# A change to a kernel

A Trainium2 kernel in raw Bass. Each change is traced through the code before it is run; then its result is given, and at the end why.

## The inputs

From the reference program:

~~~python
kernel_name = 'mk_conv_seq_d2_conv_nhwc768_r2_0c302d'
_drawn_inputs = setup_inputs
def setup_inputs(seed: int=0):
    np.random.seed(seed)
    _w = jnp.asarray
    def _rec_inputs():
        import jax
        import jax.numpy as jnp
        _gk = jax.random.key(seed)
        x = -2.692e-05 + 0.9999 * jax.random.normal(jax.random.fold_in(_gk, 1), (4, 45, 90, 384), jnp.float32)
        return x
    x = _rec_inputs()
    def _L0_conv_setup():
        import jax, jax.numpy as jnp
        import numpy as np
        NUM_BLOCKS = 8
        BLOCK = 48
        FACTOR = 1
        LAM = 0.01
        FRAC = 1.0
        SCALE = 0.02
        def _softshrink(v, lam):
            return jnp.where(v > lam, v - lam, jnp.where(v < -lam, v + lam, 0.0))
        key = jax.random.key(seed)
        k1, k2, k3, k4, k5 = jax.random.split(key, 5)
        B, H, W, C = (4, 45, 90, 384)
        x = jax.random.normal(k1, (B, H, W, C), jnp.float32)
        w1 = SCALE * jax.random.normal(k2, (2, NUM_BLOCKS, BLOCK, BLOCK * FACTOR), jnp.float32)
        b1 = SCALE * jax.random.normal(k3, (2, NUM_BLOCKS, BLOCK * FACTOR), jnp.float32)
        w2 = SCALE * jax.random.normal(k4, (2, NUM_BLOCKS, BLOCK * FACTOR, BLOCK), jnp.float32)
        b2 = SCALE * jax.random.normal(k5, (2, NUM_BLOCKS, BLOCK), jnp.float32)
        return {'x': x, 'w1': w1, 'b1': b1, 'w2': w2, 'b2': b2}
    _L0_conv_all = _L0_conv_setup()
    _L0_conv_in = {k: v for k, v in _L0_conv_all.items() if k in ('w1', 'b1', 'w2', 'b2')}
    del _L0_conv_all
    def _L1_conv_setup():
        import jax, jax.numpy as jnp
        import numpy as np
        NUM_BLOCKS = 8
        SPARSITY = 0.01
        HARD_FRAC = 1.0
        HSF = 1
        SCALE = 0.02
        def _softshrink(v, lam):
            return jnp.sign(v) * jnp.maximum(jnp.abs(v) - lam, 0.0)
        key = jax.random.key(seed)
        ks = jax.random.split(key, 5)
        B, H, W, C = (4, 45, 90, 384)
        nb, bs = (NUM_BLOCKS, C // NUM_BLOCKS)
        x = jax.random.normal(ks[0], (B, H, W, C), jnp.float32)
        w1 = SCALE * jax.random.normal(ks[1], (2, nb, bs, bs * HSF), jnp.float32)
        b1 = SCALE * jax.random.normal(ks[2], (2, nb, bs * HSF), jnp.float32)
        w2 = SCALE * jax.random.normal(ks[3], (2, nb, bs * HSF, bs), jnp.float32)
        b2 = SCALE * jax.random.normal(ks[4], (2, nb, bs), jnp.float32)
        return {'x': x, 'w1': w1, 'b1': b1, 'w2': w2, 'b2': b2}
    _L1_conv_all = _L1_conv_setup()
    _L1_conv_in = {k: v for k, v in _L1_conv_all.items() if k in ('w1', 'b1', 'w2', 'b2')}
    del _L1_conv_all
    return {'x': x, 'L0_conv_w1': _L0_conv_in['w1'], 'L0_conv_b1': _L0_conv_in['b1'], 'L0_conv_w2': _L0_conv_in['w2'], 'L0_conv_b2': _L0_conv_in['b2'], 'L1_conv_w1': _L1_conv_in['w1'], 'L1_conv_b1': _L1_conv_in['b1'], 'L1_conv_w2': _L1_conv_in['w2'], 'L1_conv_b2': _L1_conv_in['b2']}
def setup_inputs(seed=0):
    import zlib
    import numpy as np
    out = dict(_drawn_inputs(seed))
    spreads = {}
    factors = {'L0_conv_w1': 8.0,
     'L0_conv_b1': 8.0,
     'L0_conv_w2': 8.0,
     'L0_conv_b2': 8.0,
     'L1_conv_w1': 4.64,
     'L1_conv_b1': 8.0,
     'L1_conv_w2': 3.845,
     'L1_conv_b2': 3.753}
    for name, (base, spread) in spreads.items():
        noise = np.random.default_rng([zlib.crc32(name.encode()), seed]).standard_normal(out[name].shape)
        drawn = base * np.exp(spread * noise) if base else spread * noise
        out[name] = jnp.asarray(drawn.astype(out[name].dtype))
    for name, factor in factors.items():
        out[name] = (out[name] * factor).astype(out[name].dtype)
    return out
~~~

## The kernel

This version passes the check below. Parts that the changes do not touch are left out, as marked.

~~~python
from contextlib import ExitStack
import numpy as np
import concourse.bass as bass
from concourse import mybir
F32 = mybir.dt.float32
F32R = mybir.dt.float32r
ALU = mybir.AluOpType
ACT = mybir.ActivationFunctionType
B, H, W, C = 4, 45, 90, 384
KW = (H // 2 + 1)
KWP = KW + 1
BS = 48
NBLK = C // BS
LAM = 0.01
HH = H // 2 + 1
T2 = 64
PR = T2 + H
SUBS = 2
ITERS = B // SUBS
STEPK = 4
STEPS = KWP // STEPK
NM = STEPK * H
HP = (H + 1) // 2
FCH = 2
NFC = -(-HP // FCH)
XCH = 9
NXC = H // XCH
def constants():
    w, kw = np.arange(W), np.arange(KWP)
    h, kh = np.arange(H), np.arange(H)
    norm = 1 / np.sqrt(H * W)
    live = (kw < KW)
    parts = {}
    def put(name, rows):
        full = np.zeros((128, rows.shape[1]))
        full[: rows.shape[0]] = rows
        parts[name] = full
    aw = 2 * np.pi * np.outer(w, kw) / W
    put("w_fwd", np.concatenate([np.cos(aw) * live, np.sin(aw) * live], 1))
    ah = 2 * np.pi * np.outer(h, kh) / H
    co, si = np.cos(ah) * norm, np.sin(ah) * norm
    pair = lambda a, b: np.stack([a, b], 1).reshape(2 * H, H)
    put("h_cas", pair(co + si, co - si))
    put("h_re", pair(co, -si))
    put("h_im", pair(-si, -co))
    ci, sn = -np.cos(ah.T) * norm, -np.sin(ah.T) * norm
    real = np.concatenate([ci[:, :HH], sn[:, :HH]], 1)
    up = np.zeros((PR, 2 * HH))
    up[T2:] = real
    put("u0_lo", real)
    put("u0_hi", up)
    both = np.zeros((PR, 2 * H))
    both[:H] = np.concatenate([ci, sn], 1)
    both[T2:] = np.concatenate([-sn, ci], 1)
    put("u1", both)
    for name, weight, sign in (("w_pos", live * 1.0, -1), ("w_neg", live * 1.0, 1), ("w_one", live * np.where(kw == 0, 1.0, 2.0), -1)):
        rows = np.stack([np.cos(aw.T) * weight[:, None], sign * np.sin(aw.T) * weight[:, None]], 1).reshape(2 * KWP, W)
        put(name, np.concatenate([rows, rows], 0))
    put("ident", np.eye(128))
    sign = np.ones((128, 1))
    sign[BS:2 * BS] = -1
    put("sign", sign)
    at, where = 0, {}
    for name, a in parts.items():
        where[name] = (at, a.shape[1])
        at += a.shape[1]
    return np.concatenate(list(parts.values()), 1).astype(np.float32), where
class Ring:
    def __init__(self, slots, uses):
        self.uses, self.total, self.count = uses, [0] * slots, {}
        for phase, (n, adds) in uses.items():
            for c, add in enumerate(adds):
                self.total[c % n] += add
                self.count[phase, c] = self.total[c % n]
    def slot(self, phase, c):
        return c % self.uses[phase][0]
    def landed(self, it, phase, c):
        return it * self.total[self.slot(phase, c)] + self.count[phase, c]
    def vacant(self, it, phase, c):
        before = self.count[phase, c] - self.uses[phase][1][c]
        return it * self.total[self.slot(phase, c)] + before if before else None
    def ended(self, it, phase):
        n, adds = self.uses[phase]
        last = {c % n: c for c in range(len(adds))}
        return [(k, self.landed(it, phase, c)) for k, c in last.items()]
def schedule():
    order = []
    def groups(kind, l, s):
        n = 4 if kind == "fwd" else 2
        return [(kind, l, s, tuple(range(j, min(j + n, HP)))) for j in range(0, HP, n)]
    def plain(gs):
        for g in gs:
            half[0] ^= 1
            order.append(g + (half[0],))
    half = [1]
    def middle(l, s, light, start, late=(), g0=None, j0=None):
        light = list(light)
        def gap(i, h):
            if (i, -h) >= start and light:
                order.append(light.pop(0) + (h,))
        for i in range(STEPS):
            order.append(("a", l, s, i))
            if i == 0 and j0:
                order.append(("j0",) + j0)
            gap(i, 1)
            order.append(("b", l, s, i))
            if i:
                order.append(("d", l, s, i - 1))
            order.append(("c", l, s, i))
            if i:
                order.append(("t", l, s, i - 1))
            gap(i, 0)
            if i:
                order.append(("e", l, s, i - 1))
        half[0] = 0
        plain(light + list(late))
        if g0:
            order.append(("g0",) + g0)
        order.extend((k, l, s, STEPS - 1) for k in "dte")
    plain(groups("fwd", 0, 0))
    order.append(("g0", 0, 0))
    middle(0, 0, groups("fwd", 0, 1), (0, -1), g0=(0, 1))
    middle(0, 1, groups("inv", 0, 0), (1, -1), groups("fwd", 1, 0), g0=(1, 0), j0=(0, 0))
    middle(1, 0, groups("inv", 0, 1), (0, 0), groups("fwd", 1, 1), g0=(1, 1), j0=(0, 1))
    middle(1, 1, groups("inv", 1, 0), (0, 0), j0=(1, 0))
# ... lines 126 to 128 left out
def spectral_layers(nc, x, l0_w1, l0_b1, l0_w2, l0_b2, l1_w1, l1_b1, l1_w2, l1_b2, const, out, where):
    ctx = ExitStack()
    with ctx:
        sb = lambda name, shape, dt=F32: ctx.enter_context(nc.sbuf_tensor(name, shape, dt))
        sem = lambda name: ctx.enter_context(nc.semaphore(name))
        scr_f = [nc.dram_tensor(f"scr_f{s}", (H, 2 * KWP, C), F32, kind="Internal").ap() for s in range(SUBS)]
        scr_i = [[nc.dram_tensor(f"scr_i{l}{s}", (2, 2 * KWP, (HH, H)[l], C), F32, kind="Internal").ap()
                  for s in range(SUBS)] for l in range(2)]
        img = [sb(f"img{s}", [128, H, C]) for s in range(SUBS)]
        cst = sb("cst", [128, const.shape[1]])
        K = {n: cst[:, a:a + m] for n, (a, m) in where.items()}
        iw_hi = {n: sb(f"{n}_hi", [128, W], F32R) for n in ("w_pos", "w_neg", "w_one")}
        iw_lo = {n: sb(f"{n}_lo", [128, W], F32R) for n in ("w_pos", "w_neg", "w_one")}
        w1 = [sb("w1_0", [2 * BS + 1, NBLK // 2, 2 * BS]), sb("w1_1", [2 * BS + 1, NBLK, 2 * BS])]
        w2 = [sb("w2_0", [2 * BS + 1, NBLK // 2, 2 * BS]), sb("w2_1", [2 * BS + 1, NBLK, 2 * BS])]
        fring = sb("fring", [128, 2, FCH, C])
        jring = sb("jring", [128, 2, 2, C], F32R)
        with nc.sbuf_tensor("grow", [128, STEPK, C], F32) as grow, nc.sbuf_tensor("z", [128, 2, 2 * C], F32) as z:
            pass
        jmore = sb("jmore", [128, 4, 2, C], F32R)
        zf = z[:, :, :].rearrange("p k (j c) -> p k j c", c=C)
        fslots = [fring[:, 0], fring[:, 1], zf[:, 0], zf[:, 1]]
        jslots = [jring[:, 0], jring[:, 1]] + [jmore[:, k] for k in range(4)]
        xt = sb("xt", [2 * BS + 1, NBLK, NM])
        o1 = sb("o1", [2 * BS + 1, NBLK, NM])
        clip = sb("clip", [112, 2, 2 * NM])
        ss = sb("ss", [112, 4, STEPK * 2, T2])
        spec = sb("spec", [128, STEPK, C])
        et = sb("et", [128, 2, 2, C], F32R)
        ps = ctx.enter_context(nc.psum_tensor("ps", [128, 8, 512], F32))
        c_ld, w_ld, w_ok = sem("const_loaded"), sem("weights_loaded"), sem("weights_ready")
        img_clr = [sem(f"img{s}_cleared") for s in range(SUBS)]
        grow_clr, jmore_clr = sem("grow_cleared"), sem("jmore_cleared")
        ps_clr, wfix = sem("psum_cleared"), sem("weights_cleared")
        x_ld = [[sem(f"x{s}_{k}_loaded") for k in range(NXC)] for s in range(SUBS)]
        x_first = [sem(f"x_first_{k}_loaded") for k in range(NXC)]
        y_st = [[sem(f"y{s}_{k}_stored") for k in range(NXC)] for s in range(SUBS)]
        fw_mm, fw_copy = sem("fw_product"), sem("fw_copied")
        f_st = [sem(f"f_slot{k}_stored") for k in range(4)]
        mid = []
        for l in range(2):
            m = {n: sem(f"l{l}_{n}") for n in ("a_mm", "b_mm", "c_mm", "d_mm", "t_mm", "e_mm", "a_act", "a_dve",
                                               "b_act", "b_dve", "c_act", "c_dve", "d_clip", "d_ss", "t_act", "t_dve",
                                               "e_hi", "e_lo", "g_ld")}
            m["e_st"] = [sem(f"l{l}_e_slot{k}_stored") for k in range(2)]
            mid.append(m)
        j_ld = [sem(f"j_slot{k}_loaded") for k in range(6)]
        iw_mm, iw_add = sem("iw_product"), sem("iw_added")
        f_adds = [32] * (NFC - 1) + [16]
        f_ring = Ring(4, {(0, 0): (4, f_adds), (0, 1): (2, f_adds), (1, 0): (4, f_adds), (1, 1): (4, f_adds)})
        JC = (-(-HH // 2), HP)
        j_ring = Ring(6, {(0, 0): (2, [16] * JC[0]), (0, 1): (2, [16] * JC[0]),
                          (1, 0): (2, [16] * JC[1]), (1, 1): (6, [16] * JC[1])})
        jobs_of = lambda l, c: min(2 * c + 2, HP) if l == 0 else c + 1
        order = schedule()
        def fw_count(it, l, s):
            return (it * 2 + l) * SUBS + s
        def mid_count(it, s, i):
            return (it * SUBS + s) * STEPS + i
        def inv_rows(l, j):
            if l == 0:
                return [j, H - j] if j else [0]
            return [2 * j, 2 * j + 1][: H - 2 * j]
        def dve_copy(dst, src):
            return nc.vector.tensor_copy(dst, src)
        def dve_relu(dst, src):
            return nc.vector.tensor_scalar(dst, src, 0.0, None, ALU.max)
        def dve_mid(dve, l, s, it):
            m, nb = mid[l], (2, 4)[l]
            def d_ss(n):
                for q in range(nb):
                    dve.wait_ge(m["d_clip"], n * nb + q + 1)
                    rows = (2 * BS, T2 + BS)[l]
                    for r in range(2):
                        part = slice(r * NM, (r + 1) * NM)
                        dst = ss[0:rows, 2 * q + r, 0:STEPK, 0:H] if l == 0 else ss[0:rows, q, r:2 * STEPK:2, 0:H]
                        last = nc.vector.scalar_tensor_tensor(
                            out=dst, in0=clip[0:rows, q, part].rearrange("p (k m) -> p k m", m=H), scalar=2 * LAM,
                            in1=ps[0:rows, 4 + q, part].rearrange("p (k m) -> p k m", m=H), op0=ALU.min, op1=ALU.subtract)
                    last.then_inc(m["d_ss"], 1)
            def e_lo(n):
                for q in range(nb):
                    dve.wait_ge(m["e_hi"], n * nb + q + 1)
                    rows = (T2 + 2 * HH, 2 * H)[l]
                    nc.vector.tensor_tensor(et[0:rows, q % 2, 1, :], ps[0:rows, 4 + q, 0:C],
                                            et[0:rows, q % 2, 0, :].bitcast(F32), ALU.subtract).then_inc(m["e_lo"], 1)
            def first(i):
                n = mid_count(it, s, i)
                for q in range(1, nb, 2):
                    a_copy(dve, dve_copy, l, n, q, "a_dve")
                for q in range(1, nb, 2):
                    b_copy(dve, dve_copy, l, n, q, "b_dve")
                for q in range(1, nb, 2):
                    c_relu(dve, dve_relu, l, n, q, "c_dve")
            def rest(i):
                n = mid_count(it, s, i)
                d_ss(n)
                for q in range(1, nb, 2):
                    t_copy(dve, dve_copy, l, n, q, "t_dve")
                e_lo(n)
            def both(i, second):
                n, o = mid_count(it, s, i), mid_count(it, s, i - 1)
                for q in range(1, nb, 2):
                    a_copy(dve, dve_copy, l, n, q, "a_dve")
                d_ss(o)
                for q in range(1, nb, 2):
                    b_copy(dve, dve_copy, l, n, q, "b_dve")
                for q in range(1, nb, 2):
                    t_copy(dve, dve_copy, l, o, q, "t_dve")
                for q in range(1, nb, 2):
                    c_relu(dve, dve_relu, l, n, q, "c_dve")
                e_lo(o)
            skewed(dve, first, rest, both)
        def copy_fwd(eng, it, l, s, j, half):
            ph, c = fw_count(it, l, s), j // FCH
            rows = T2 + 2 * KWP if 2 * j + 1 < H else 2 * KWP
            if f_ring.vacant(it, (l, s), c) is not None:
                eng.wait_ge(f_st[f_ring.slot((l, s), c)], f_ring.vacant(it, (l, s), c))
            eng.wait_ge(fw_mm, ph * HP + j + 1)
            dst, src = fslots[f_ring.slot((l, s), c)][0:rows, j % FCH, :], ps[0:rows, 4 * half + j % 4, 0:C]
            nc.scalar.activation(dst, src, ACT.Copy).then_inc(fw_copy, 1)
        def load_x(eng, b, s, k, loaded):
            eng.dma_start(img[s][0:W, k * XCH:(k + 1) * XCH, :],
                          x[b, k * XCH:(k + 1) * XCH].rearrange("h w c -> w h c")).then_inc(loaded, 16)
        def a_copy(eng, copy, l, n, q, done):
            nb = (2, 4)[l]
            eng.wait_ge(mid[l]["a_mm"], n * nb + q + 1)
            if l == 0:
                dst, src = z[0:PR, q, 0:C], ps[0:PR, q, 0:C]
            else:
                dst = z[0:PR, q // 2, :].rearrange("p (b r c) -> p b r c", r=2, c=BS)[:, :, q % 2, :]
                src = ps[0:PR, q, 0:C].rearrange("p (b c) -> p b c", c=BS)
            copy(dst, src).then_inc(mid[l][done], 1)
        def b_copy(eng, copy, l, n, q, done):
            nb = (2, 4)[l]
            eng.wait_ge(mid[l]["b_mm"], n * nb + q + 1)
            pair, b0, bank = (q, 0, 2 + q) if l == 0 else (q // 2, 4 * (q % 2), q)
            dst = xt[0:2 * BS, b0:b0 + 4, pair * 2 * H:(pair + 1) * 2 * H].rearrange("p b (k m) -> p b k m", k=2)
            src = ps[0:2 * BS, bank, :].rearrange("p (b k m) -> p b k m", b=4, k=2)[:, :, :, 0:H]
            copy(dst, src).then_inc(mid[l][done], 1)
        def c_relu(eng, relu, l, n, q, done):
            nb = (2, 4)[l]
            eng.wait_ge(mid[l]["c_mm"], n * nb + q + 1)
            dst = o1[0:2 * BS, 2 * q:2 * q + 2, :].rearrange("p b n -> p (b n)")
            relu(dst, ps[0:2 * BS, q, 0:2 * NM]).then_inc(mid[l][done], 1)
        def t_copy(eng, copy, l, n, q, done):
            nb = (2, 4)[l]
            eng.wait_ge(mid[l]["t_mm"], n * nb + q + 1)
            if l == 0:
                dst, src = spec[0:PR, q, :], ps[0:PR, 6 + q, 0:C]
            else:
                dst = spec[0:PR, q, :].rearrange("p (b c) -> p b c", c=BS)
                src = ps[0:PR, 4 + q, :].rearrange("p (b c) -> p b c", c=T2)[:, :, 0:BS]
            copy(dst, src).then_inc(mid[l][done], 1)
        def act_copy(dst, src):
            return nc.scalar.activation(dst, src, ACT.Copy)
        def act_relu(dst, src):
            return nc.scalar.activation(dst, src, ACT.Relu)
        def stage_copies(eng, kind, copy, relu, l, n, parity):
            name = "act" if parity == 0 else "dve"
            for q in range(parity, (2, 4)[l], 2):
                if kind == "a":
                    a_copy(eng, copy, l, n, q, "a_" + name)
                elif kind == "b":
                    b_copy(eng, copy, l, n, q, "b_" + name)
                elif kind == "c":
                    c_relu(eng, relu, l, n, q, "c_" + name)
                elif kind == "t":
                    t_copy(eng, copy, l, n, q, "t_" + name)
        block = ctx.enter_context(nc.Block())
        @block.sync
        def _(sp):
            def load_g(it, l, s, i):
                rows = scr_f[s].rearrange("h (e k) c -> (h e) k c", e=2)
                sp.dma_start(grow[0:2 * H, :, :], rows[:, i * STEPK:(i + 1) * STEPK, :]).then_inc(mid[l]["g_ld"], 16)
            def load_j(it, l, s, c):
                rows = scr_i[l][s].rearrange("e q h c -> (e q) h c")
                h0, h1 = 2 * c, min(2 * c + 2, (HH, H)[l])
                k = j_ring.slot((l, s), c)
                sp.dma_start(jslots[k][0:4 * KWP, 0:h1 - h0, :].bitcast(F32), rows[:, h0:h1, :]).then_inc(j_ld[k], 16)
            for k in range(NXC):
                sp.wait_ge(img_clr[0], k + 1)
                load_x(sp, 0, 0, k, x_first[k])
            for it in range(ITERS):
                for kind, l, s, *what in order:
                    m, nb, ph = mid[l], (2, 4)[l], fw_count(it, l, s)
                    if kind == "g0":
                        for k, n in f_ring.ended(it, (l, s)):
                            sp.wait_ge(f_st[k], n)
                        if (l, s) == (0, 1):
                            sp.wait_ge(m["a_mm"], (mid_count(it, 0, 0) + STEPS) * nb)
                        sp.wait_ge(grow_clr, it + 1)
                        load_g(it, l, s, 0)
                    if kind == "a" and what[0] + 1 < STEPS:
                        sp.wait_ge(m["a_mm"], (mid_count(it, s, what[0]) + 1) * nb)
                        load_g(it, l, s, what[0] + 1)
                    if kind == "e":
                        i = what[0]
                        for q in range(nb):
                            sp.wait_ge(m["e_lo"], mid_count(it, s, i) * nb + q + 1)
                            if l == 0:
                                for t in range(2):
                                    kk = STEPK * i + 2 * q + t
                                    dst = scr_i[0][s][:, 2 * kk:2 * kk + 2].rearrange("e u h c -> (u h) e c")
                                    sp.dma_start(dst, et[t * T2:t * T2 + 2 * HH, q % 2, :, :].bitcast(F32)).then_inc(m["e_st"][q % 2], 16)
                            else:
                                kk = STEPK * i + q
                                dst = scr_i[1][s][:, 2 * kk:2 * kk + 2].rearrange("e u h c -> (u h) e c")
                                sp.dma_start(dst, et[0:2 * H, q % 2, :, :].bitcast(F32)).then_inc(m["e_st"][q % 2], 16)
                    if kind == "fwd":
                        jobs = what[0]
                        for c in range(jobs[0] // FCH, jobs[-1] // FCH + 1):
                            j0, j1 = c * FCH, min((c + 1) * FCH, HP)
                            sp.wait_ge(fw_copy, ph * HP + j1)
                            k = f_ring.slot((l, s), c)
                            for t in range(2):
                                n = len(range(2 * j0 + t, min(2 * j1, H), 2))
                                if n:
                                    dst = scr_f[s][2 * j0 + t:2 * j0 + t + 2 * n - 1:2].rearrange("h q c -> q h c")
                                    sp.dma_start(dst, fslots[k][t * T2:t * T2 + 2 * KWP, 0:n, :]).then_inc(f_st[k], 16)
                    if kind == "j0":
                        for k in range(2):
                            sp.wait_ge(m["e_st"][k], (mid_count(it, s, 0) + STEPS) * 32)
                        if (l, s) != (0, 0):
                            sp.wait_ge(iw_mm, ph * HP)
                        for c in range(j_ring.uses[l, s][0]):
                            load_j(it, l, s, c)
                    if kind == "inv":
                        R, jobs = j_ring.uses[l, s][0], what[0]
                        for c in range(R, JC[l]):
                            if jobs[0] < jobs_of(l, c - R) <= jobs[-1] + 1:
                                sp.wait_ge(iw_mm, ph * HP + jobs_of(l, c - R))
                                load_j(it, l, s, c)
        @block.gpsimd
        def _(pool):
            clears = [(img[0][T2:128, k * XCH:(k + 1) * XCH, :], 0.0, img_clr[0]) for k in range(3)]
            clears += [(t[:, :, :], 0.0, wfix) for t in (w1[0], w1[1], w2[0], w2[1])]
            clears += [(ss[:, :, :, :], 0.0, wfix), (xt[2 * BS:2 * BS + 1, :, :], 1.0, wfix), (o1[2 * BS:2 * BS + 1, :, :], 1.0, wfix),
                       (jring[4 * KWP:128, :, :, :].bitcast(F32), 0.0, wfix)]
            clears += [(img[1][T2:128, k * XCH:(k + 1) * XCH, :], 0.0, img_clr[1]) for k in range(NXC)]
            done = {}
            for t, v, which in clears:
                done[which.name] = done.get(which.name, 0) + 1
                nc.gpsimd.memset(t, v).then_inc(which, 1)
                pool.wait_ge(which, done[which.name])
            pool.wait_ge(c_ld, 16)
            for n in iw_hi:
                nc.gpsimd.tensor_copy(iw_hi[n][:, :], K[n]).then_inc(w_ok, 1)
            pool.wait_ge(w_ok, 3)
            for n in iw_hi:
                nc.gpsimd.tensor_tensor(iw_lo[n][:, :], K[n], iw_hi[n][:, :].bitcast(F32), ALU.subtract).then_inc(w_ok, 1)
            pool.wait_ge(w_ld, 16 * 18)
            for t in (w1[1], w2[1]):
                v = t[0:2 * BS, :, 0:BS]
                nc.gpsimd.tensor_scalar(v, v, K["sign"][0:2 * BS, :], None, ALU.mult).then_inc(w_ok, 1)
            for n, t in enumerate(w2):
                pool.wait_ge(w_ok, 8 + n)
                v = t[2 * BS:2 * BS + 1, :, :]
                nc.gpsimd.tensor_scalar(v, v, LAM, None, ALU.add).then_inc(w_ok, 1)
            for k in range(NXC):
                load_x(pool, 1, 1, k, x_ld[1][k])
            for it in range(ITERS):
                for s in range(SUBS):
                    ph = fw_count(it, 1, s)
                    for k in range(NXC + 1):
                        if k < NXC:
                            pool.wait_ge(iw_add, ph * HP + min(-(-(k + 1) * XCH // 2), HP))
                            pool.dma_start(out[it * SUBS + s, k * XCH:(k + 1) * XCH].rearrange("h w c -> w h c"),
                                           img[s][0:W, k * XCH:(k + 1) * XCH, :]).then_inc(y_st[s][k], 16)
                        if k > 0 and it + 1 < ITERS:
                            pool.wait_ge(y_st[s][k - 1], 16 * (it + 1))
                            load_x(pool, (it + 1) * SUBS + s, s, k - 1, x_ld[s][k - 1])
            for s in range(SUBS):
                for k in range(NXC):
                    pool.wait_ge(y_st[s][k], 16 * ITERS)
        @block.scalar
        def _(act):
            act.dma_start(cst[:, :], const).then_inc(c_ld, 16)
            act.wait_ge(wfix, 4)
            n = 2 * BS
            for t, a, b in ((w1[0], l0_w1, l0_b1), (w2[0], l0_w2, l0_b2)):
                for j in range(2):
                    act.dma_start(t[j * BS:(j + 1) * BS, :, j * BS:(j + 1) * BS],
                                  a[0, j::2].rearrange("n i o -> i n o")).then_inc(w_ld, 16)
                act.dma_start(t[n:n + 1, :, :], b[0:1].rearrange("a (q j) o -> a q (j o)", j=2)).then_inc(w_ld, 16)
            for t, a, b in ((w1[1], l1_w1, l1_b1), (w2[1], l1_w2, l1_b2)):
                for i in range(2):
                    for o in range(2):
                        act.dma_start(t[i * BS:(i + 1) * BS, :, o * BS:(o + 1) * BS],
                                      a[i ^ o].rearrange("n i o -> i n o")).then_inc(w_ld, 16)
                for o in range(2):
                    act.dma_start(t[n:n + 1, :, o * BS:(o + 1) * BS], b[o:o + 1]).then_inc(w_ld, 16)
            act.wait_ge(ps_clr, 1)
            for it in range(ITERS):
                for kind, l, s, *what in order:
                    m, nb = mid[l], (2, 4)[l]
                    if kind == "fwd":
                        for j in what[0]:
                            copy_fwd(act, it, l, s, j, what[1])
                    if kind in ("a", "b", "c", "t"):
                        stage_copies(act, kind, act_copy, act_relu, l, mid_count(it, s, what[0]), 0)
                    if kind == "d":
                        n, rows = mid_count(it, s, what[0]), (2 * BS, T2 + BS)[l]
                        for q in range(nb):
                            if q >= 2:
                                act.wait_ge(m["d_ss"], n * nb + q - 1)
                            act.wait_ge(m["d_mm"], n * nb + q + 1)
                            act_relu(clip[0:rows, q % 2, :], ps[0:rows, 4 + q, 0:2 * NM]).then_inc(m["d_clip"], 1)
                    if kind == "e":
                        n, rows = mid_count(it, s, what[0]), (T2 + 2 * HH, 2 * H)[l]
                        for q in range(nb):
                            act.wait_ge(m["e_mm"], n * nb + q + 1)
                            if (s, what[0]) != (0, 0) or q >= 2:
                                act.wait_ge(m["e_st"][q % 2], 32 * n + 16 * (q // 2))
                            act_copy(et[0:rows, q % 2, 0, :], ps[0:rows, 4 + q, 0:C]).then_inc(m["e_hi"], 1)
        @block.vector
        def _(dve):
            nc.vector.memset(ps[:, :, :], 0.0).then_inc(ps_clr, 1)
            dve.wait_ge(img_clr[0], 3)
            for k in range(3, NXC):
                nc.vector.memset(img[0][T2:128, k * XCH:(k + 1) * XCH, :], 0.0).then_inc(img_clr[0], 1)
            for it in range(ITERS):
                nc.vector.memset(grow[T2:128, :, :], 0.0).then_inc(grow_clr, 1)
                for kind, l, s, *what in order:
                    m, nb, ph = mid[l], (2, 4)[l], fw_count(it, l, s)
                    if (kind, l, s) == ("j0", 1, 1):
                        dve.wait_ge(m["e_mm"], (mid_count(it, s, 0) + STEPS) * nb)
                        nc.vector.memset(jmore[4 * KWP:128, :, :, :].bitcast(F32), 0.0).then_inc(jmore_clr, 1)
                    if kind in ("a", "b", "c", "t"):
                        stage_copies(dve, kind, dve_copy, dve_relu, l, mid_count(it, s, what[0]), 1)
                    if kind == "d":
                        n, rows = mid_count(it, s, what[0]), (2 * BS, T2 + BS)[l]
                        for q in range(nb):
                            dve.wait_ge(m["d_clip"], n * nb + q + 1)
                            for r in range(2):
                                part = slice(r * NM, (r + 1) * NM)
                                dst = ss[0:rows, 2 * q + r, 0:STEPK, 0:H] if l == 0 else ss[0:rows, q, r:2 * STEPK:2, 0:H]
                                last = nc.vector.scalar_tensor_tensor(
                                    out=dst, in0=clip[0:rows, q % 2, part].rearrange("p (k m) -> p k m", m=H), scalar=2 * LAM,
                                    in1=ps[0:rows, 4 + q, part].rearrange("p (k m) -> p k m", m=H), op0=ALU.min, op1=ALU.subtract)
                            last.then_inc(m["d_ss"], 1)
                    if kind == "e":
                        n, rows = mid_count(it, s, what[0]), (T2 + 2 * HH, 2 * H)[l]
                        for q in range(nb):
                            dve.wait_ge(m["e_hi"], n * nb + q + 1)
                            nc.vector.tensor_tensor(et[0:rows, q % 2, 1, :], ps[0:rows, 4 + q, 0:C],
                                                    et[0:rows, q % 2, 0, :].bitcast(F32), ALU.subtract).then_inc(m["e_lo"], 1)
                    if kind == "inv":
                        for j in what[0]:
                            dve.wait_ge(iw_mm, ph * HP + j + 1)
                            hs = inv_rows(l, j)
                            bank = 4 * what[1] + 2 * (j % 2)
                            if len(hs) == 1:
                                y, p = img[s][0:W, hs[0], :], ps[0:W, bank, 0:C]
                            else:
                                y, p = img[s][0:W, hs[0]:hs[1] + 1:hs[1] - hs[0], :], ps[0:W, bank:bank + 2, 0:C]
                            nc.vector.tensor_tensor(y, p, y, ALU.add).then_inc(iw_add, 1)
        @block.tensor
        def _(pe):
            mm = nc.tensor.matmul
            pe.wait_ge(c_ld, 16)
            pe.wait_ge(ps_clr, 1)
            tenant = [None, None]
            def vacate(half):
                for sem_, n in tenant[half] or []:
                    pe.wait_ge(sem_, n)
            def fwd(l, s, it, jobs, half):
                ph = fw_count(it, l, s)
                vacate(half)
                for j in jobs:
                    for k in range(NXC):
                        if l == 0 and 2 * j <= k * XCH < 2 * j + 2:
                            if (it, s) == (0, 0):
                                pe.wait_ge(x_first[k], 16)
                            else:
                                pe.wait_ge(x_ld[s][k], 16 * (it + s))
                    if l == 1 and j == 0:
                        pe.wait_ge(iw_add, (ph - 1) * HP)
                    for t in range(2):
                        h = 2 * j + t
                        if h < H:
                            last = mm(ps[t * T2:t * T2 + 2 * KWP, 4 * half + j % 4, 0:C], K["w_fwd"], img[s][:, h, :], start=True, stop=True)
                    last.then_inc(fw_mm, 1)
                tenant[half] = [(fw_copy, ph * HP + jobs[-1] + 1)]
            def inv(l, s, it, jobs, half):
                ph = fw_count(it, l, s)
                vacate(half)
                if (l, s) == (1, 1):
                    pe.wait_ge(jmore_clr, it + 1)
                for j in jobs:
                    c, at = (j // 2, j % 2) if l == 0 else (j, 0)
                    k = j_ring.slot((l, s), c)
                    if at == 0:
                        pe.wait_ge(j_ld[k], j_ring.landed(it, (l, s), c))
                    for t, _h in enumerate(inv_rows(l, j)):
                        n = ("w_pos", "w_neg")[t] if l == 0 else "w_one"
                        bank, row = 4 * half + 2 * (j % 2) + t, jslots[k][:, at if l == 0 else t, :]
                        mm(ps[0:W, bank, 0:C], iw_hi[n][:, :], row, start=True, stop=False)
                        last = mm(ps[0:W, bank, 0:C], iw_lo[n][:, :], row, start=False, stop=True)
                    last.then_inc(iw_mm, 1)
                tenant[half] = [(iw_add, ph * HP + jobs[-1] + 1)]
            def stage(kind, l, s, it, i):
                m, nb = mid[l], (2, 4)[l]
                half = nb // 2
                def a_h(n):
                    pe.wait_ge(m["g_ld"], 16 * (n + 1))
                    vacate(0)
                    for q in range(nb):
                        pair, name = (q, "h_cas") if l == 0 else (q // 2, ("h_re", "h_im")[q % 2])
                        for t in range(2):
                            last = mm(ps[t * T2:t * T2 + H, q, 0:C], K[name], grow[:, 2 * pair + t, :], start=True, stop=True)
                        last.then_inc(m["a_mm"], 1)
                def b_transpose(n):
                    for q in range(nb):
                        pair, b0, bank = (q, 0, 2 + q) if l == 0 else (q // 2, 4 * (q % 2), q)
                        if l == 0:
                            pe.wait_ge(m[("a_act", "a_dve")[q]], n + 1)
                        elif q % 2 == 0:
                            pe.wait_ge(m["a_act"], n * 2 + pair + 1)
                            pe.wait_ge(m["a_dve"], n * 2 + pair + 1)
                        for b in range(4):
                            last = nc.tensor.transpose(ps[0:2 * BS, bank, b * 128:b * 128 + PR],
                                                       z[0:PR, pair, (b0 + b) * 2 * BS:(b0 + b + 1) * 2 * BS], K["ident"][0:PR, 0:PR])
                        last.then_inc(m["b_mm"], 1)
                def c_block(n):
                    pe.wait_ge(m["b_act"], (n + 1) * half)
                    pe.wait_ge(m["b_dve"], (n + 1) * half)
                    for q in range(nb):
                        for b in range(2):
                            last = mm(ps[0:2 * BS, q, b * NM:(b + 1) * NM], w1[l][:, 2 * q + b, :], xt[:, 2 * q + b, :], start=True, stop=True)
                        last.then_inc(m["c_mm"], 1)
                    tenant[0] = [(m["c_act"], (n + 1) * half), (m["c_dve"], (n + 1) * half)]
# ... lines 561 to 573 left out
                def t_transpose(n):
                    pe.wait_ge(m["d_ss"], (n + 1) * nb)
                    for q in range(nb):
                        rows, wide, bank = (2 * BS, 2 * BS, 6 + q) if l == 0 else (T2 + BS, 128, 4 + q)
                        for b in range(4):
                            modes = ss[0:rows, b, 2 * q:2 * q + 2, :].rearrange("p k m -> p (k m)")[:, 0:PR]
                            last = nc.tensor.transpose(ps[0:PR, bank, b * wide:b * wide + rows], modes, K["ident"][0:rows, 0:rows])
                        last.then_inc(m["t_mm"], 1)
# ... lines 582 to 607 left out
def kernel(**inputs):
# ... lines 609 to 611 left out
    const, where = constants()
# ... lines 613 to 617 left out
    for name, a in arrays.items():
        args.append(nc.dram_tensor(name, a.shape, mybir.dt.from_np(a.dtype), kind="ExternalInput").ap())
    out = nc.dram_tensor("y", (B, H, W, C), F32, kind="ExternalOutput").ap()
# ... lines 621 to 624 left out
~~~

## The check

Each version is built for the chip and then run in the instruction-level simulator with its race detector on. The run must end, and the outputs must be finite and agree with the reference within bounds. A version can fail by a data race, a semaphore race, a deadlock, NaN or inf, wrong values, a read of memory that it has not written, or a refusal by the build. The simulator fills memory that was never written with NaN and refuses most reads of bytes that still belong to an earlier tile.

## Change 1, to the kernel above

~~~diff
--- before.py
+++ after.py
@@ -23,8 +23,9 @@
 HP = (H + 1) // 2
 FCH = 2
 NFC = -(-HP // FCH)
-XCH = 9
+XCH = 5
 NXC = H // XCH
+POOL_CLEARS = 6
 def constants():
     w, kw = np.arange(W), np.arange(KWP)
     h, kh = np.arange(H), np.arange(H)
@@ -119,7 +120,7 @@
         order.extend((k, l, s, STEPS - 1) for k in "dte")
     plain(groups("fwd", 0, 0))
     order.append(("g0", 0, 0))
-    middle(0, 0, groups("fwd", 0, 1), (0, -1), g0=(0, 1))
+    middle(0, 0, [], (0, 0), groups("fwd", 0, 1), g0=(0, 1))
     middle(0, 1, groups("inv", 0, 0), (1, -1), groups("fwd", 1, 0), g0=(1, 0), j0=(0, 0))
     middle(1, 0, groups("inv", 0, 1), (0, 0), groups("fwd", 1, 1), g0=(1, 1), j0=(0, 1))
     middle(1, 1, groups("inv", 1, 0), (0, 0), j0=(1, 0))
@@ -141,27 +142,25 @@
         iw_lo = {n: sb(f"{n}_lo", [128, W], F32R) for n in ("w_pos", "w_neg", "w_one")}
         w1 = [sb("w1_0", [2 * BS + 1, NBLK // 2, 2 * BS]), sb("w1_1", [2 * BS + 1, NBLK, 2 * BS])]
         w2 = [sb("w2_0", [2 * BS + 1, NBLK // 2, 2 * BS]), sb("w2_1", [2 * BS + 1, NBLK, 2 * BS])]
-        fring = sb("fring", [128, 2, FCH, C])
         jring = sb("jring", [128, 2, 2, C], F32R)
         with nc.sbuf_tensor("grow", [128, STEPK, C], F32) as grow, nc.sbuf_tensor("z", [128, 2, 2 * C], F32) as z:
             pass
         jmore = sb("jmore", [128, 4, 2, C], F32R)
-        zf = z[:, :, :].rearrange("p k (j c) -> p k j c", c=C)
-        fslots = [fring[:, 0], fring[:, 1], zf[:, 0], zf[:, 1]]
+        fslots = [z[:, k, :].rearrange("p (j c) -> p j c", c=C) for k in range(2)] + [grow[:, 2 * k:2 * k + 2, :] for k in range(2)]
         jslots = [jring[:, 0], jring[:, 1]] + [jmore[:, k] for k in range(4)]
         xt = sb("xt", [2 * BS + 1, NBLK, NM])
         o1 = sb("o1", [2 * BS + 1, NBLK, NM])
         clip = sb("clip", [112, 2, 2 * NM])
         ss = sb("ss", [112, 4, STEPK * 2, T2])
         spec = sb("spec", [128, STEPK, C])
-        et = sb("et", [128, 2, 2, C], F32R)
+        et = sb("et", [128, 4, 2, C], F32R)
         ps = ctx.enter_context(nc.psum_tensor("ps", [128, 8, 512], F32))
         c_ld, w_ld, w_ok = sem("const_loaded"), sem("weights_loaded"), sem("weights_ready")
         img_clr = [sem(f"img{s}_cleared") for s in range(SUBS)]
         grow_clr, jmore_clr = sem("grow_cleared"), sem("jmore_cleared")
+        late_clr = sem("img0_rest_cleared")
         ps_clr, wfix = sem("psum_cleared"), sem("weights_cleared")
         x_ld = [[sem(f"x{s}_{k}_loaded") for k in range(NXC)] for s in range(SUBS)]
-        x_first = [sem(f"x_first_{k}_loaded") for k in range(NXC)]
         y_st = [[sem(f"y{s}_{k}_stored") for k in range(NXC)] for s in range(SUBS)]
         fw_mm, fw_copy = sem("fw_product"), sem("fw_copied")
         f_st = [sem(f"f_slot{k}_stored") for k in range(4)]
@@ -170,12 +169,12 @@
             m = {n: sem(f"l{l}_{n}") for n in ("a_mm", "b_mm", "c_mm", "d_mm", "t_mm", "e_mm", "a_act", "a_dve",
                                                "b_act", "b_dve", "c_act", "c_dve", "d_clip", "d_ss", "t_act", "t_dve",
                                                "e_hi", "e_lo", "g_ld")}
-            m["e_st"] = [sem(f"l{l}_e_slot{k}_stored") for k in range(2)]
+            m["e_st"] = [sem(f"l{l}_e_slot{k}_stored") for k in range((2, 4)[l])]
             mid.append(m)
         j_ld = [sem(f"j_slot{k}_loaded") for k in range(6)]
         iw_mm, iw_add = sem("iw_product"), sem("iw_added")
         f_adds = [32] * (NFC - 1) + [16]
-        f_ring = Ring(4, {(0, 0): (4, f_adds), (0, 1): (2, f_adds), (1, 0): (4, f_adds), (1, 1): (4, f_adds)})
+        f_ring = Ring(4, {(l, s): (4, f_adds) for l in range(2) for s in range(SUBS)})
         JC = (-(-HH // 2), HP)
         j_ring = Ring(6, {(0, 0): (2, [16] * JC[0]), (0, 1): (2, [16] * JC[0]),
                           (1, 0): (2, [16] * JC[1]), (1, 1): (6, [16] * JC[1])})
@@ -193,52 +192,6 @@
             return nc.vector.tensor_copy(dst, src)
         def dve_relu(dst, src):
             return nc.vector.tensor_scalar(dst, src, 0.0, None, ALU.max)
-        def dve_mid(dve, l, s, it):
-            m, nb = mid[l], (2, 4)[l]
-            def d_ss(n):
-                for q in range(nb):
-                    dve.wait_ge(m["d_clip"], n * nb + q + 1)
-                    rows = (2 * BS, T2 + BS)[l]
-                    for r in range(2):
-                        part = slice(r * NM, (r + 1) * NM)
-                        dst = ss[0:rows, 2 * q + r, 0:STEPK, 0:H] if l == 0 else ss[0:rows, q, r:2 * STEPK:2, 0:H]
-                        last = nc.vector.scalar_tensor_tensor(
-                            out=dst, in0=clip[0:rows, q, part].rearrange("p (k m) -> p k m", m=H), scalar=2 * LAM,
-                            in1=ps[0:rows, 4 + q, part].rearrange("p (k m) -> p k m", m=H), op0=ALU.min, op1=ALU.subtract)
-                    last.then_inc(m["d_ss"], 1)
-            def e_lo(n):
-                for q in range(nb):
-                    dve.wait_ge(m["e_hi"], n * nb + q + 1)
-                    rows = (T2 + 2 * HH, 2 * H)[l]
-                    nc.vector.tensor_tensor(et[0:rows, q % 2, 1, :], ps[0:rows, 4 + q, 0:C],
-                                            et[0:rows, q % 2, 0, :].bitcast(F32), ALU.subtract).then_inc(m["e_lo"], 1)
-            def first(i):
-                n = mid_count(it, s, i)
-                for q in range(1, nb, 2):
-                    a_copy(dve, dve_copy, l, n, q, "a_dve")
-                for q in range(1, nb, 2):
-                    b_copy(dve, dve_copy, l, n, q, "b_dve")
-                for q in range(1, nb, 2):
-                    c_relu(dve, dve_relu, l, n, q, "c_dve")
-            def rest(i):
-                n = mid_count(it, s, i)
-                d_ss(n)
-                for q in range(1, nb, 2):
-                    t_copy(dve, dve_copy, l, n, q, "t_dve")
-                e_lo(n)
-            def both(i, second):
-                n, o = mid_count(it, s, i), mid_count(it, s, i - 1)
-                for q in range(1, nb, 2):
-                    a_copy(dve, dve_copy, l, n, q, "a_dve")
-                d_ss(o)
-                for q in range(1, nb, 2):
-                    b_copy(dve, dve_copy, l, n, q, "b_dve")
-                for q in range(1, nb, 2):
-                    t_copy(dve, dve_copy, l, o, q, "t_dve")
-                for q in range(1, nb, 2):
-                    c_relu(dve, dve_relu, l, n, q, "c_dve")
-                e_lo(o)
-            skewed(dve, first, rest, both)
         def copy_fwd(eng, it, l, s, j, half):
             ph, c = fw_count(it, l, s), j // FCH
             rows = T2 + 2 * KWP if 2 * j + 1 < H else 2 * KWP
@@ -306,9 +259,7 @@
                 h0, h1 = 2 * c, min(2 * c + 2, (HH, H)[l])
                 k = j_ring.slot((l, s), c)
                 sp.dma_start(jslots[k][0:4 * KWP, 0:h1 - h0, :].bitcast(F32), rows[:, h0:h1, :]).then_inc(j_ld[k], 16)
-            for k in range(NXC):
-                sp.wait_ge(img_clr[0], k + 1)
-                load_x(sp, 0, 0, k, x_first[k])
+            sp.dma_start(cst[:, :], const).then_inc(c_ld, 16)
             for it in range(ITERS):
                 for kind, l, s, *what in order:
                     m, nb, ph = mid[l], (2, 4)[l], fw_count(it, l, s)
@@ -330,11 +281,11 @@
                                 for t in range(2):
                                     kk = STEPK * i + 2 * q + t
                                     dst = scr_i[0][s][:, 2 * kk:2 * kk + 2].rearrange("e u h c -> (u h) e c")
-                                    sp.dma_start(dst, et[t * T2:t * T2 + 2 * HH, q % 2, :, :].bitcast(F32)).then_inc(m["e_st"][q % 2], 16)
+                                    sp.dma_start(dst, et[t * T2:t * T2 + 2 * HH, q, :, :].bitcast(F32)).then_inc(m["e_st"][q], 16)
                             else:
                                 kk = STEPK * i + q
                                 dst = scr_i[1][s][:, 2 * kk:2 * kk + 2].rearrange("e u h c -> (u h) e c")
-                                sp.dma_start(dst, et[0:2 * H, q % 2, :, :].bitcast(F32)).then_inc(m["e_st"][q % 2], 16)
+                                sp.dma_start(dst, et[0:2 * H, q, :, :].bitcast(F32)).then_inc(m["e_st"][q], 16)
                     if kind == "fwd":
                         jobs = what[0]
                         for c in range(jobs[0] // FCH, jobs[-1] // FCH + 1):
@@ -347,8 +298,8 @@
                                     dst = scr_f[s][2 * j0 + t:2 * j0 + t + 2 * n - 1:2].rearrange("h q c -> q h c")
                                     sp.dma_start(dst, fslots[k][t * T2:t * T2 + 2 * KWP, 0:n, :]).then_inc(f_st[k], 16)
                     if kind == "j0":
-                        for k in range(2):
-                            sp.wait_ge(m["e_st"][k], (mid_count(it, s, 0) + STEPS) * 32)
+                        for e_st in m["e_st"]:
+                            sp.wait_ge(e_st, (mid_count(it, s, 0) + STEPS) * (32, 16)[l])
                         if (l, s) != (0, 0):
                             sp.wait_ge(iw_mm, ph * HP)
                         for c in range(j_ring.uses[l, s][0]):
@@ -359,9 +310,23 @@
                             if jobs[0] < jobs_of(l, c - R) <= jobs[-1] + 1:
                                 sp.wait_ge(iw_mm, ph * HP + jobs_of(l, c - R))
                                 load_j(it, l, s, c)
+        def load_weights(pool):
+            n = 2 * BS
+            for t, a, b in ((w1[0], l0_w1, l0_b1), (w2[0], l0_w2, l0_b2)):
+                for j in range(2):
+                    pool.dma_start(t[j * BS:(j + 1) * BS, :, j * BS:(j + 1) * BS],
+                                  a[0, j::2].rearrange("n i o -> i n o")).then_inc(w_ld, 16)
+                pool.dma_start(t[n:n + 1, :, :], b[0:1].rearrange("a (q j) o -> a q (j o)", j=2)).then_inc(w_ld, 16)
+            for t, a, b in ((w1[1], l1_w1, l1_b1), (w2[1], l1_w2, l1_b2)):
+                for i in range(2):
+                    for o in range(2):
+                        pool.dma_start(t[i * BS:(i + 1) * BS, :, o * BS:(o + 1) * BS],
+                                      a[i ^ o].rearrange("n i o -> i n o")).then_inc(w_ld, 16)
+                for o in range(2):
+                    pool.dma_start(t[n:n + 1, :, o * BS:(o + 1) * BS], b[o:o + 1]).then_inc(w_ld, 16)
         @block.gpsimd
         def _(pool):
-            clears = [(img[0][T2:128, k * XCH:(k + 1) * XCH, :], 0.0, img_clr[0]) for k in range(3)]
+            clears = [(img[0][T2:128, k * XCH:(k + 1) * XCH, :], 0.0, img_clr[0]) for k in range(POOL_CLEARS)]
             clears += [(t[:, :, :], 0.0, wfix) for t in (w1[0], w1[1], w2[0], w2[1])]
             clears += [(ss[:, :, :, :], 0.0, wfix), (xt[2 * BS:2 * BS + 1, :, :], 1.0, wfix), (o1[2 * BS:2 * BS + 1, :, :], 1.0, wfix),
                        (jring[4 * KWP:128, :, :, :].bitcast(F32), 0.0, wfix)]
@@ -371,6 +336,16 @@
                 done[which.name] = done.get(which.name, 0) + 1
                 nc.gpsimd.memset(t, v).then_inc(which, 1)
                 pool.wait_ge(which, done[which.name])
+                if which is img_clr[0]:
+                    load_x(pool, 0, 0, done[which.name] - 1, x_ld[0][done[which.name] - 1])
+                    if done[which.name] == POOL_CLEARS:
+                        for k in range(POOL_CLEARS, NXC):
+                            pool.wait_ge(late_clr, k - POOL_CLEARS + 1)
+                            load_x(pool, 0, 0, k, x_ld[0][k])
+                if t is clears[POOL_CLEARS + 3][0]:
+                    load_weights(pool)
+            for k in range(NXC):
+                load_x(pool, 1, 1, k, x_ld[1][k])
             pool.wait_ge(c_ld, 16)
             for n in iw_hi:
                 nc.gpsimd.tensor_copy(iw_hi[n][:, :], K[n]).then_inc(w_ok, 1)
@@ -385,8 +360,6 @@
                 pool.wait_ge(w_ok, 8 + n)
                 v = t[2 * BS:2 * BS + 1, :, :]
                 nc.gpsimd.tensor_scalar(v, v, LAM, None, ALU.add).then_inc(w_ok, 1)
-            for k in range(NXC):
-                load_x(pool, 1, 1, k, x_ld[1][k])
             for it in range(ITERS):
                 for s in range(SUBS):
                     ph = fw_count(it, 1, s)
@@ -403,26 +376,12 @@
                     pool.wait_ge(y_st[s][k], 16 * ITERS)
         @block.scalar
         def _(act):
-            act.dma_start(cst[:, :], const).then_inc(c_ld, 16)
-            act.wait_ge(wfix, 4)
-            n = 2 * BS
-            for t, a, b in ((w1[0], l0_w1, l0_b1), (w2[0], l0_w2, l0_b2)):
-                for j in range(2):
-                    act.dma_start(t[j * BS:(j + 1) * BS, :, j * BS:(j + 1) * BS],
-                                  a[0, j::2].rearrange("n i o -> i n o")).then_inc(w_ld, 16)
-                act.dma_start(t[n:n + 1, :, :], b[0:1].rearrange("a (q j) o -> a q (j o)", j=2)).then_inc(w_ld, 16)
-            for t, a, b in ((w1[1], l1_w1, l1_b1), (w2[1], l1_w2, l1_b2)):
-                for i in range(2):
-                    for o in range(2):
-                        act.dma_start(t[i * BS:(i + 1) * BS, :, o * BS:(o + 1) * BS],
-                                      a[i ^ o].rearrange("n i o -> i n o")).then_inc(w_ld, 16)
-                for o in range(2):
-                    act.dma_start(t[n:n + 1, :, o * BS:(o + 1) * BS], b[o:o + 1]).then_inc(w_ld, 16)
             act.wait_ge(ps_clr, 1)
             for it in range(ITERS):
                 for kind, l, s, *what in order:
                     m, nb = mid[l], (2, 4)[l]
                     if kind == "fwd":
+                        act.wait_ge(grow_clr, it + 1)
                         for j in what[0]:
                             copy_fwd(act, it, l, s, j, what[1])
                     if kind in ("a", "b", "c", "t"):
@@ -438,15 +397,14 @@
                         n, rows = mid_count(it, s, what[0]), (T2 + 2 * HH, 2 * H)[l]
                         for q in range(nb):
                             act.wait_ge(m["e_mm"], n * nb + q + 1)
-                            if (s, what[0]) != (0, 0) or q >= 2:
-                                act.wait_ge(m["e_st"][q % 2], 32 * n + 16 * (q // 2))
-                            act_copy(et[0:rows, q % 2, 0, :], ps[0:rows, 4 + q, 0:C]).then_inc(m["e_hi"], 1)
+                            if n > 0:
+                                act.wait_ge(m["e_st"][q], (32, 16)[l] * n)
+                            act_copy(et[0:rows, q, 0, :], ps[0:rows, 4 + q, 0:C]).then_inc(m["e_hi"], 1)
         @block.vector
         def _(dve):
             nc.vector.memset(ps[:, :, :], 0.0).then_inc(ps_clr, 1)
-            dve.wait_ge(img_clr[0], 3)
-            for k in range(3, NXC):
-                nc.vector.memset(img[0][T2:128, k * XCH:(k + 1) * XCH, :], 0.0).then_inc(img_clr[0], 1)
+            for k in range(POOL_CLEARS, NXC):
+                nc.vector.memset(img[0][T2:128, k * XCH:(k + 1) * XCH, :], 0.0).then_inc(late_clr, 1)
             for it in range(ITERS):
                 nc.vector.memset(grow[T2:128, :, :], 0.0).then_inc(grow_clr, 1)
                 for kind, l, s, *what in order:
@@ -471,8 +429,8 @@
                         n, rows = mid_count(it, s, what[0]), (T2 + 2 * HH, 2 * H)[l]
                         for q in range(nb):
                             dve.wait_ge(m["e_hi"], n * nb + q + 1)
-                            nc.vector.tensor_tensor(et[0:rows, q % 2, 1, :], ps[0:rows, 4 + q, 0:C],
-                                                    et[0:rows, q % 2, 0, :].bitcast(F32), ALU.subtract).then_inc(m["e_lo"], 1)
+                            nc.vector.tensor_tensor(et[0:rows, q, 1, :], ps[0:rows, 4 + q, 0:C],
+                                                    et[0:rows, q, 0, :].bitcast(F32), ALU.subtract).then_inc(m["e_lo"], 1)
                     if kind == "inv":
                         for j in what[0]:
                             dve.wait_ge(iw_mm, ph * HP + j + 1)
@@ -498,10 +456,7 @@
                 for j in jobs:
                     for k in range(NXC):
                         if l == 0 and 2 * j <= k * XCH < 2 * j + 2:
-                            if (it, s) == (0, 0):
-                                pe.wait_ge(x_first[k], 16)
-                            else:
-                                pe.wait_ge(x_ld[s][k], 16 * (it + s))
+                            pe.wait_ge(x_ld[s][k], 16 * (it + 1))
                     if l == 1 and j == 0:
                         pe.wait_ge(iw_add, (ph - 1) * HP)
                     for t in range(2):
~~~

### Trace

1. Hunks in order.
   - `XCH` becomes 5, so `NXC` = 9. `POOL_CLEARS = 6` is new.
   - `schedule`: `fwd(0,1)` is no longer light work inside `middle(0,0)` but its `late` part.
   - Buffers: `fring` goes. `fslots` 0,1 are now the halves of `z`, and slots 2,3 are `grow[:, 0:2]` and `grow[:, 2:4]`. `et` grows to 4 slots.
   - Semaphores: `late_clr` appears, `x_first` goes, and `e_st` has (2, 4)[l] members. `f_ring` uses 4 slots in all phases.
   - `dve_mid` goes.
   - SP loads `cst` and no longer loads x. Stores from `et` use slot q, and the `j0` wait is rescaled.
   - Pool loads x for sub 0, the weights, and x for sub 1 earlier.
   - ACT loses its DMAs, waits for `grow_clr` before `fwd`, and waits `e_st[q]` when `n > 0`.
   - DVE clears img0 chunks 6..8 with `late_clr`. PE waits `x_ld` at `16 * (it + 1)`.

2. Space and semaphores. `fring` held 2*2*384*4 = 6144 bytes per partition, and the two extra `et` slots take 2*2*384*4 = 6144. The sum is unchanged. Semaphores in the printed code come to about 104, under the 256 on the core, of which some are reserved.

3. Do the nine chunks cover img and the reads? 9*5 = 45 = H. Job j waits where `2 * j <= k * XCH < 2 * j + 2`: k=0 at j=0, k=1 (row 5) at j=2 (rows 4,5), k=4 (row 20) at j=10, k=8 (row 40) at j=20. Each wait precedes the first matmul that reads its chunk.
   Output: chunk k waits for ceil(5(k+1)/2) adds. k=0 gives 3 jobs (rows 0..5), and k=8 gives 23. The load over chunk k-1 follows its `y_st` wait. Covered.

4. Who clears and loads img0? Pool clears chunks 0..5, waits each on `img_clr[0]`, then loads chunk `done-1`. At done=6 it waits `late_clr` 1, 2, 3 and loads 6, 7, 8. DVE makes those clears right after the PSUM memset with no wait before them, so no cycle exists. `x_ld[0][k]` gets 16 at it=0 and 32 at it=1; `x_ld[1][k]` the same, since the prologue load counts for it=0. The PE values 16 and 32 match. All increments come from Pool's queue, and the second load is issued only after the first value was consumed (through `iw_add`, `y_st`). Sub 1's loads follow the whole clears loop, including its nine waited clears.

5. Weights. `clears[POOL_CLEARS + 3]` is index 9: 0..5 img, 6 `w1[0]`, 7 `w1[1]`, 8 `w2[0]`, 9 `w2[1]`. Its memset was waited, so all four tensors are zero before the DMAs. DMAs: 2*(2+1) + 2*(4+2) = 18, matching `16 * 18`. No transpose is involved, so the Pool queue may issue them. `wfix` still reaches 8 and `w_ok` 10. The PE waits on these are in left-out lines; nothing in the diff changes their totals. The removed ACT wait on `wfix` 4 guarded only the weight loads that moved with it.

6. The riskiest sharing: does ACT write `z` or `grow` while another reads them? In `middle(0,0)` the late groups come after a(5), b(5), c(5), e(4). `copy_fwd` waits `fw_mm` at `ph * HP + j + 1`; that matmul follows the reads of `grow` in a(5) and of `z` in b(5). The Trainium skill's TensorE page states that matmuls start and complete in program order. The copy is thus after those reads. The DVE and ACT writes of `z` at a(5) were waited by PE before b(5), and the load into `grow` by `g_ld` before a(5). The same argument holds for fwd(1,0) and fwd(1,1), which are late parts, if all their groups follow a(5). They do: they sit in `plain(light + list(late))`.

7. The way back: does `load_g` or `a_copy` overwrite slots still being stored? At `g0`, SP waits all of `f_ring.ended`: chunks 8..11 lie on slots 0..3. Per phase, slots 0..2 gain 96 and slot 3 gains 80. Only then does it issue `load_g`. PE's a(0) waits `g_ld`, and `a_copy` waits `a_mm`, so `z` is also safe. Within a phase chunk 4 waits for chunk 0's 32. For phase (0,0) chunks 0..3, `vacant` gives None even at it=1; the earlier stores were then covered by the `g0` wait of (1,1), and by what step 8 shows.

8. The second iteration and `jmore`, which lies over `grow` and `z` (3072 = 1536 + 1536 elements). Could fwd(0,0) at it=1 write over `jmore` slots that inv(1,1) still reads? The tail of `schedule` is left out; as far as inv(1,1) is in the order, DVE waits `iw_mm` for each job before its memset of `grow` increments `grow_clr`. ACT now has `act.wait_ge(grow_clr, it + 1)` before `copy_fwd`, so it follows both the last read and the memset of rows 64:128. At it=0 the same wait orders the first memset before slots 2,3. DVE reaches the memset without needing ACT's new work, so there is no hang.

9. Values in unused rows. a reads `grow` on 128 rows with weights zero from row 90. Rows 90..111 may now hold copied values and 112..127 the memset zeros; all are finite. Copies of rows 0:112 take rows 48..63 from PSUM cleared or written earlier, also finite. ACT's writes reach PE through `fw_copy`, the store, `g0` and `g_ld`. The last chunk writes 48 rows, and only t=0 is stored. No unwritten byte is read.

10. `et` and `e_st`. Layer 0: two DMAs per q and step, so 32n before step n. Layer 1: one DMA, so 16n. At `j0` the totals after six steps are 6*32 = 192 and 6*16 = 96, matching the SP wait for s=0; s=1 gives 384 and 192.
    Layers share slots 0,1. At layer 1, n=0 ACT has no wait: may layer 0's last stores still read `et`? Step 0's `load_g(1)` is issued before `j0`, so `g_ld` does not close it. But `middle(1,0)` starts light work at (0,0): an inv(0,1) group stands in the gap of i=0, before e(0). PE there waits `j_ld`, loaded after SP's `e_st` waits; `e_mm` then carries the order to ACT. At it=1, layer 0's first e follows inv(1,1) with loads after `j0` of (1,1). At it=1 layer 1 has the same inv chain as before.

11. PSUM halves. `middle(0,0)` now appends six groups on halves 1,0,1,0,1,0. The first calls `vacate(1)`, the second `vacate(0)` with c's tenants from `c_block`. a(0) of the next phase also calls `vacate(0)`, waiting on the last `fw_copy`. What d waits for is left out, but the late work of `middle(0,1)` (two inv groups and six fwd) likewise ends on half 0. Empty `light` makes `gap` do nothing.

12. Queue cycles. ACT after e(4) needs `fw_mm`, and slot waits need SP, which stores e(4) and then the fwd chunks in that same order. PE needs `fw_copy` of earlier groups only. SP's `g0` needs the last fwd copies, which precede d(5) on ACT. No cycle.

13. Forecast: no fault is found. The riskiest access is the forward copy into `grow` and `z`, closed by the `fw_mm` wait within an iteration, the `f_ring.ended` waits at `g0`, and the new `grow_clr` wait across iterations. What is left is the risk in unprinted waits. A pass is expected.

Verdict before the run: it passes the check (chance of passing: 88 in 100).

### Result

The version passed the check.

## Why change 1 passed

A near version failed with a data race:

~~~text
RaceCondition: Single-core race (core 0)
WRITE(grow) without proper synchronization with prior op WRITE(grow) which is DVE instruction #5, but this WRITE is only synchronized with DVE instructions through #1.
Prior Instruction I-3196 : DVE Memset out=[dt.float32@grow_set+98304:[[1536, 64], [1, 1536]]] mode=Const constant=0  update:S[grow_cleared]++1
Current Instruction I-1325 : ACT Activation wait:S[fw_product]>=5 out=[dt.float32@grow_set:[[1536, 112], [1, 384]]] in=[dt.float32@ps_set+2048:[[4096, 112], [1, 384]], 0, 1, 0] func=ActivationFunctionType.Copy  update:S[fw_copied]++1
~~~

From that version to this one (the hunks that bear on the fault; one other is left out):

~~~diff
--- before.py
+++ after.py
@@ -428,4 +382,5 @@
                     m, nb = mid[l], (2, 4)[l]
                     if kind == "fwd":
+                        act.wait_ge(grow_clr, it + 1)
                         for j in what[0]:
                             copy_fwd(act, it, l, s, j, what[1])
~~~

The riskiest move puts forward copies into `grow`. With `fslots` slots 2 and 3 now `grow[:, 2 * k:2 * k + 2, :]`, ACT writes rows 0 to 111 of a buffer whose rows from 64 up DVE clears in each iteration. `act.wait_ge(grow_clr, it + 1)` before `copy_fwd` orders the two.

Of the two hunks, only this one is printed. The line numbers (428 to 382) show that 46 lines go before it, which is the length of `dve_mid`, a helper that the printed lines define but never call; that the left-out hunk is this removal is inferred. Its message fits exactly. DVE instruction #5 is the `grow` memset, after the PSUM memset and the three `late_clr` clears. ACT was ordered only through #1, by `act.wait_ge(ps_clr, 1)`. The ACT instruction waits for `fw_product` 5, so it is j = 4, chunk 2, slot 2, from bank 4 (offset 2048), on 64 + 48 = 112 rows. The rule, from the message and the code, is that two writers of the same bytes on different engines need an order between them, such as a semaphore wait; here `fw_mm` carries nothing of DVE's memset.

In iteration 1 the same wait also holds ACT until DVE has passed its `inv` jobs, some of whose rows lie in `jmore` over `grow` and `z`. No run isolates that part (not run). Elsewhere `fw_mm` orders a copy after PE's reads, and `f_ring.ended` orders the stores before `load_g`.

On a chip. No chip run of this version is shown, and a pass in the simulator leaves that open.

The trace in hindsight. The forecast was right. Step 8 decided it: "At it=0 the same wait orders the first memset before slots 2,3" is the exact pair in the near version's message. Steps 6 and 7 close the other sharing of `z` and `grow`. The recounts hold: 104 semaphores, 18 weight DMAs, slot totals 96 and 80, `e_st` totals 192 and 96, twelve inverse groups less ten in gaps leaving two. Steps 8 and 10 rest partly on the left-out tail of `schedule`, step 5 on unprinted PE waits, and step 11 on the unprinted wait of d. The pass settles these doubts for the simulator only.

To carry over. When a ring slot is moved onto a buffer that another engine clears, check that the slot's new writer is ordered after that clear in every iteration; a wait on the producer of its source data does not cover it unless that producer was itself ordered after the clear.
